# A change to a kernel

A Trainium2 kernel in Tile for eight cores. Each change is traced through the code before it is run; then its result is given, and at the end why.

## The inputs

From the reference program:

~~~python
kernel_name = 'mk_prb_d1_jaxref_r8_7d6433'
~~~

The reference program's inputs, by name, type and shape, before any split over the cores:

~~~text
L0_attn_x: bfloat16 [8, 512, 128]
L0_attn_W_Q: bfloat16 [128, 128]
L0_attn_W_K: bfloat16 [128, 128]
L0_attn_W_V: bfloat16 [128, 128]
L0_attn_W_O: bfloat16 [128, 128]
L0_ffn_Wg: bfloat16 [8, 128]
L0_ffn_W1: bfloat16 [8, 352, 128]
L0_ffn_W2: bfloat16 [8, 128, 352]
L0_ffn_W3: bfloat16 [8, 352, 128]
~~~

## The kernel

This version passes the check below.

~~~python
import math
from contextlib import ExitStack
import numpy as np
from concourse import bass, mybir
from concourse.libnrt import PhysicalAddress, get_dma_mask_from_physical, logical_to_physical_core_id
from concourse.kernels.custom_comms.mesh import tile_mesh_allgather_device
F32 = mybir.dt.float32
I32 = mybir.dt.int32
BF16 = mybir.dt.bfloat16
AF = mybir.ActivationFunctionType
ALU = mybir.AluOpType
AX = mybir.AxisListType
NT = 4
NH = 16
HD = 8
NG = 4
NE = 8
HID = 352
CAP = 192
CH = [(0, 128), (128, 128), (256, 96)]
ALL8 = ("core_a", "core_b", "hbm")
GROUPS = [list(range(8))]
STAND = 1.2
FILL = 1000
ISQ = 1.0 / math.sqrt(HD)
def input_shard_spec():
    return {
        "L0_attn_x": (ALL8, None, None),
        "L0_ffn_W1": (ALL8, None, None),
        "L0_ffn_W2": (ALL8, None, None),
        "L0_ffn_W3": (ALL8, None, None),
    }
def rope_table():
    inv = 1.0 / 10000.0 ** (np.arange(0, HD, 2, dtype=np.float32) / HD)
    t = (4 * np.arange(128)[:, None] + np.arange(4)[None, :]).astype(np.float32)
    f = t[:, :, None] * inv[None, None, :].astype(np.float32)
    cos = np.repeat(np.cos(f), 2, axis=-1)
    sin = np.repeat(np.sin(f), 2, axis=-1)
    sin[..., 0::2] *= -1.0
    p = np.arange(128)
    slot = np.stack([p, np.where(p < 64, p + 128, p - 64), p + 64], axis=1)
    return np.concatenate([np.stack([cos, sin], axis=1).reshape(128, 64), slot], axis=1).astype(np.float32)
def kernel(tc, ins, outs):
    nc = tc.nc
    x, out = ins["L0_attn_x"], outs[0]
    ET_ = mybir.EngineType
    with (
        tc.sbuf_pool(name="c", bufs=1) as cp,
        tc.sbuf_pool(name="w", bufs=2) as wk,
        tc.tile_pool(name="dr", bufs=1, space=bass.MemoryType.DRAM) as drp,
        tc.sbuf_pool(name="pt", bufs=5) as ptp,
        tc.psum_pool(name="sc", bufs=2) as scp,
        tc.psum_pool(name="av", bufs=1) as avp,
        tc.psum_pool(name="mm", bufs=3) as mmp,
        ExitStack() as order,
    ):
        order.enter_context(
            tc.manual_schedule(engines={ET_.PE, ET_.Activation, ET_.DVE, ET_.Pool})
        )
        V, G, S, T = nc.vector, nc.gpsimd, nc.scalar, nc.tensor
        def mm(shape, dt, name):
            return mmp.tile(shape, dt, tag="mm", name=name)
        xt = cp.tile([128, NT, 128], BF16, name="xt")
        nc.sync.dma_start(out=xt[:], in_=x[0].rearrange("(p i) d -> p i d", i=NT))
        wn = cp.tile([128, 4, 128], BF16, name="wn")
        gn = cp.tile([8, 128], BF16, name="gn")
        tabs = cp.tile([128, 67], F32, name="tabs")
        tab = tabs[:, 0:64].rearrange("p (a i d) -> p a i d", a=2, i=NT)
        nc.sync.dma_start(out=wn[:, 0, :], in_=ins["L0_attn_W_Q"][:, :])
        nc.scalar.dma_start(out=wn[:, 1, :], in_=ins["L0_attn_W_K"][:, :])
        nc.sync.dma_start(out=wn[:, 2, :], in_=ins["L0_attn_W_V"][:, :])
        en = cp.tile([128, 2, 3, 128], BF16, name="en")
        e2 = cp.tile([128, HID], BF16, name="e2")
        for k, nm in enumerate(["L0_ffn_W1", "L0_ffn_W3"]):
            nc.sync.dma_start(
                out=en[:, k, 0:2, :], in_=ins[nm][0, 0:256, :].rearrange("(c p) d -> p c d", p=128)
            )
            nc.sync.dma_start(out=en[0:96, k, 2, :], in_=ins[nm][0, 256:352, :])
        nc.sync.dma_start(out=e2[:], in_=ins["L0_ffn_W2"][0])
        nc.sync.dma_start(out=wn[:, 3, :], in_=ins["L0_attn_W_O"][:, :])
        ident = cp.tile([128, 128], BF16, name="ident")
        G.memset(ident[:], 0.0)
        G.affine_select(
            out=ident[:], in_=ident[:], compare_op=ALU.not_equal, fill=1.0, base=0,
            pattern=[[-1, 128]], channel_multiplier=1,
        )
        warm = cp.tile([128, 1], F32, name="warm")
        V.memset(warm[:], 0.0)
        S.activation(warm[:], warm[:], AF.Exp)
        nc.scalar.dma_start(
            out=tabs[:], in_=nc.inline_tensor(rope_table(), name="rope")[:, :]
        )
        nc.scalar.dma_start(out=gn[:], in_=ins["L0_ffn_Wg"][:, :])
        negones = cp.tile([128, 128], BF16, name="negones")
        V.memset(negones[:], -1.0)
        qp = [cp.tile([128, NT, 4, 32], BF16, name=f"qp{g}") for g in range(NG)]
        kp = [cp.tile([128, NT, 4, 32], BF16, name=f"kp{g}") for g in range(NG)]
        QT = [cp.tile([128, 2, 512], BF16, name=f"QT{g}") for g in range(NG)]
        vaug = cp.tile([128, NT, NH, 32], BF16, name="vaug")
        twice = float(np.frombuffer(np.array([0x3F803F80], np.uint32).tobytes(), np.float32)[0])
        V.memset(kp[0][:, :, :, 24:32], -1.0)
        V.memset(qp[0][:, :, :, 24:32], 0.0)
        V.memset(vaug[:, :, :, 8:32].bitcast(F32), twice)
        mhalf = cp.tile([128, NT], F32, name="mhalf")
        G.memset(mhalf[:], -0.5)
        tri = cp.tile([128, 128], BF16, name="tri")
        G.memset(tri[:], 1.0)
        G.affine_select(
            out=tri[:], in_=tri[:], compare_op=ALU.is_ge, fill=0.0, base=0,
            pattern=[[1, 128]], channel_multiplier=-1,
        )
        G.affine_select(
            out=tri[:], in_=tri[:], compare_op=ALU.not_equal, fill=-1024.0, base=0,
            pattern=[[-1, 128]], channel_multiplier=1,
        )
        A = scp.tile([128, 2, 512], F32, tag="sc", name="A")
        B = scp.tile([128, 2, 1024], BF16, tag="sc", name="B")
        pj0 = A[:, 0, 0:256].rearrange("p (i c) -> p i c", i=NT)
        wb0 = A[:, 0, 256:320]
        Av = avp.tile([128, 512], F32, tag="av", name="Av")
        def spin(n, t=None):
            for _ in range(n):
                T.matmul(Av[:, 384:512] if t is None else t, lhsT=negones[:], rhs=negones[:], start=True, stop=True)
        spin(18)
        px = mm([128, 4, 128], BF16, "px")
        for i in range(NT):
            T.transpose(px[:, i, :], xt[:, i, :], ident[:])
        xT = cp.tile([128, NT, 128], BF16, name="xT")
        S.copy(xT[:], px[:])
        st = cp.tile([128, NT, 6], F32, name="st")
        mv = cp.tile([128, NT, 2], F32, name="mv")
        for i in range(NT):
            V.bn_stats(st[:, i, :], xt[:, i, :])
        for i in range(NT):
            V.bn_aggr(mv[:, i, :], st[:, i, :])
        rs = cp.tile([128, NT], F32, name="rs")
        rs2 = cp.tile([128, NT], F32, name="rs2")
        rs2b = cp.tile([128, NT, 128], BF16, name="rs2b")
        xn = cp.tile([128, NT, 128], BF16, name="xn")
        G.tensor_scalar(rs2[:], mv[:, :, 1], 1e-5, None, op0=ALU.add)
        G.tensor_tensor(rs[:], rs2[:], mhalf[:], op=ALU.pow)
        G.tensor_tensor(rs2[:], rs[:], rs[:], op=ALU.mult)
        G.tensor_copy(rs2b[:], rs2[:].unsqueeze(2).to_broadcast([128, NT, 128]))
        WT = cp.tile([128, 392], BF16, name="WT")
        w4 = WT[:, 0:256].rearrange("p (g k c) -> p g k c", g=4, k=2)
        pw = mm([128, 2, 128], BF16, "pw")
        spin(6)
        for k in range(2):
            T.transpose(pw[:, k, :], wn[:, k, :], ident[:])
        S.copy(w4, pw[:].rearrange("p k (g c) -> p g k c", g=4))
        wvc = cp.tile([128, 128], BF16, name="wvc")
        wvs = cp.tile([128, 1], F32, name="wvs")
        rtab = cp.tile([128, 2, NT, HD], F32, name="rtab")
        V.tensor_reduce(wvs[:], wn[:, 2, :], axis=AX.X, op=ALU.add)
        V.tensor_scalar(wvs[:], wvs[:], 1.0 / 128, None, op0=ALU.mult)
        V.tensor_scalar(wvc[:], wn[:, 2, :], wvs[:, 0:1], None, op0=ALU.subtract)
        V.tensor_tensor(
            rtab[:], tab, rs[:].unsqueeze(1).unsqueeze(3).to_broadcast([128, 2, NT, HD]), op=ALU.mult
        )
        wbs = cp.tile([128, 264], F32, name="wbs")
        pp = cp.tile([128, NT, 264], F32, name="pp")
        spin(6)
        for i in range(NT):
            T.matmul(pj0[:, i, :], lhsT=xT[:, i, :], rhs=WT[:, 0:64], start=True, stop=True)
        T.matmul(wb0, lhsT=negones[:], rhs=WT[:, 0:64], start=True, stop=True)
        S.copy(wbs[:, 0:64], wb0)
        for i in range(NT):
            V.scalar_tensor_tensor(
                pp[:, i, 0:64], wbs[:, 0:64], mv[:, i, 0:1], pj0[:, i, :], op0=ALU.mult, op1=ALU.add
            )
        nq = cp.tile([128, NT, 32], F32, name="nq")
        nk = cp.tile([128, NG, NT, 4], BF16, name="nk")
        zz_ = cp.tile([128, NT, 16], F32, name="zz_")
        zi = cp.tile([128, NT, 16], I32, name="zi")
        def norms(g):
            sq = wk.tile([128, NT, 8, HD], F32, name="sq")
            P = pp[:, :, g * 64 : g * 64 + 64].rearrange("p i (h d) -> p i h d", h=8)
            o = nq[:, :, g * 8 : g * 8 + 4]
            if g == 0:
                S.activation(sq[:], P, AF.Square)
                V.tensor_reduce(nq[:, :, 0:8], sq[:], axis=AX.X, op=ALU.add)
                G.tensor_copy(nk[:, g], nq[:, :, 4:8])
                G.tensor_tensor(o, o, rs2[:].unsqueeze(2).to_broadcast([128, NT, 4]), op=ALU.mult)
                return
            G.tensor_tensor(sq[:], P, P, op=ALU.mult)
            G.tensor_tensor(sq[:, :, :, 0:4], sq[:, :, :, 0:4], sq[:, :, :, 4:8], op=ALU.add)
            G.tensor_tensor(sq[:, :, :, 0:2], sq[:, :, :, 0:2], sq[:, :, :, 2:4], op=ALU.add)
            G.tensor_tensor(nk[:, g], sq[:, :, 4:8, 0], sq[:, :, 4:8, 1], op=ALU.add)
            G.tensor_tensor(o, sq[:, :, 0:4, 0], sq[:, :, 0:4, 1], op=ALU.add)
            G.tensor_tensor(o, o, rs2[:].unsqueeze(2).to_broadcast([128, NT, 4]), op=ALU.mult)
        def ksum(g, ps):
            for i in range(NT):
                T.matmul(ps, lhsT=rs2b[:, i, :], rhs=nk[:, g, i, :], start=(i == 0), stop=(i == NT - 1))
        def standin(g, ps):
            zs = zz_[:, :, g * 4 : g * 4 + 4]
            zo = zi[:, :, g * 4 : g * 4 + 4]
            return [
                lambda: V.scalar_tensor_tensor(
                    zs, nq[:, :, g * 8 : g * 8 + 4], STAND * STAND / 512,
                    ps.unsqueeze(1).to_broadcast([128, NT, 4]), op0=ALU.mult, op1=ALU.mult,
                ),
                lambda: V.tensor_scalar(zo, zs.bitcast(I32), 0.5, 531919360.0, op0=ALU.mult, op1=ALU.add),
                lambda: V.tensor_copy(qp[g][:, :, :, 24], zo.bitcast(F32)),
            ]
        def rope(g, E, hook=lambda k: None):
            P = pp[:, :, g * 64 : g * 64 + 64].rearrange("p i (h d) -> p i h d", h=8)
            C = rtab[:, 0].unsqueeze(2).to_broadcast([128, NT, 8, HD])
            Sn = rtab[:, 1].unsqueeze(2).to_broadcast([128, NT, 8, HD])
            a = wk.tile([128, NT, 8, HD], F32, name="ra")
            b = wk.tile([128, NT, 8, HD], F32, name="rb")
            q = wk.tile([128, NT, 8, HD], F32, name="rq")
            E.tensor_tensor(b[:, :, :, 0::2], P[:, :, :, 1::2], Sn[:, :, :, 0::2], op=ALU.mult)
            E.tensor_tensor(b[:, :, :, 1::2], P[:, :, :, 0::2], Sn[:, :, :, 1::2], op=ALU.mult)
            E.tensor_tensor(a[:], P, C, op=ALU.mult)
            if g == 0:
                norms(0)
            E.tensor_tensor(q[:], a[:], b[:], op=ALU.add)
            D = S.copy if g == 0 else G.tensor_copy
            if g == 0:
                S.copy(wbs[:, 64:264], wbr)
                for i in range(NT):
                    S.mul(vaug[:, i, :, 0:8], pV[:, i, :].rearrange("p (h d) -> p h d", h=NH), rs[:, i : i + 1])
            E.tensor_copy(kp[g][:, :, :, 0:8], q[:, :, 4:8, :])
            E.tensor_copy(qp[g][:, :, :, 0:8], q[:, :, 0:4, :])
            D(kp[g][:, :, :, 8:16], q[:, :, 4:8, :])
            D(qp[g][:, :, :, 16:24], q[:, :, 0:4, :])
            hook(0)
            E.tensor_tensor(kp[g][:, :, :, 16:24], q[:, :, 4:8, :], kp[g][:, :, :, 0:8], op=ALU.subtract)
            hook(1)
            E.tensor_tensor(qp[g][:, :, :, 8:16], q[:, :, 0:4, :], qp[g][:, :, :, 0:8], op=ALU.subtract)
        pqs = {}
        def flip(g, k):
            if k == 1 and g > 0:
                t = mm([128, 2, 512], BF16, "pq")
                pqs[g, 0], pqs[g, 1] = t[:, 0], t[:, 1]
                pqs[g] = t
            for i in range(NT):
                T.transpose(
                    pqs[g, k][:, i * 128 : i * 128 + 128],
                    (qp[g], kp[g])[k][:, i].rearrange("p j c -> p (j c)"), ident[:],
                )
        pvT = B[:, 1, 512:640]
        pgT = B[:, 1, 640:648]
        T.transpose(pvT, wvc[:], ident[:])
        T.transpose(pgT, gn[:], ident[0:8, 0:8])
        spin(10)
        S.copy(WT[:, 264:392], pvT)
        S.copy(WT[:, 256:264], pgT)
        pV = mm([128, NT, 128], F32, "pV")
        for i in range(NT):
            T.matmul(pV[:, i, :], lhsT=xT[:, i, :], rhs=WT[:, 264:392], start=True, stop=True)
        wbr = Av[:, 0:200]
        T.matmul(wbr, lhsT=negones[:], rhs=WT[:, 64:264], start=True, stop=True)
        rest = []
        for i in range(NT):
            if i % 2 == 0:
                r = mm([128, 2, 200], F32, "rest")
            rest.append(r[:, i % 2, :])
            T.matmul(rest[i], lhsT=xT[:, i, :], rhs=WT[:, 64:264], start=True, stop=True)
        ET = HID * 2 + 3 * 128
        mine = cp.tile([128, ET], BF16, name="mine")
        every = cp.tile([128, NE, ET], BF16, name="every")
        pe = [B[:, 0, 0:384], B[:, 0, 384:768], B[:, 1, 0:384]]
        for k in range(2):
            for c, (o, n) in enumerate(CH):
                T.transpose(pe[k][:, o : o + n], en[0:n, k, c, :], ident[0:n, 0:n])
        for c, (o, n) in enumerate(CH):
            T.transpose(pe[2][0:n, c * 128 : c * 128 + 128], e2[:, o : o + n], ident[:])
        A0 = A[:, 0, 320:448]
        spin(9, A0)
        def centre(lo, hi, tiles=range(NT)):
            for i in tiles:
                V.scalar_tensor_tensor(
                    pp[:, i, lo:hi], wbs[:, lo:hi], mv[:, i, 0:1], rest[i][:, lo - 64 : hi - 64],
                    op0=ALU.mult, op1=ALU.add,
                )
        pqs[0, 0], pqs[0, 1] = A[:, 1, 0:256].bitcast(BF16), Av[:, 256:512].bitcast(BF16)
        ps0 = A[:, 1, 256:260]
        parts = standin(0, ps0)
        def hook(k):
            if k == 0:
                ksum(0, ps0)
            parts[k]()
        rope(0, V, hook)
        for i in range(NT):
            G.tensor_scalar(
                xn[:, i, :], xt[:, i, :], mv[:, i, 0:1], rs[:, i : i + 1], op0=ALU.subtract, op1=ALU.mult
            )
        parts[2]()
        S.copy(mine[:, 0:HID], pe[0][:, 0:HID])
        flip(0, 1)
        centre(64, 128)
        spin(4, A0)
        S.copy(QT[0][:, 1], pqs[0, 1])
        S.copy(mine[:, HID : 2 * HID], pe[1][:, 0:HID])
        flip(0, 0)
        V.tensor_copy(QT[0][:, 0], pqs[0, 0])
        S.copy(mine[:, 2 * HID : 2 * HID + 256], pe[2][:, 0:256])
        S.copy(mine[0:96, 2 * HID + 256 :], pe[2][0:96, 256:384])
        order.close()
        order.enter_context(tc.manual_schedule(engines={ET_.PE, ET_.Activation}))
        G.memset(mine[96:128, 2 * HID + 256 :], 0.0)
        tile_mesh_allgather_device(tc, every[:], mine[:], "R p f -> S p R f", replica_groups=GROUPS)
        for g in range(1, NG):
            G.memset(qp[g][:, :, :, 24:32], 0.0)
            G.memset(kp[g][:, :, :, 24:32], -1.0)
        iota = cp.tile([128, CAP], F32, name="iota")
        G.iota(iota[:], pattern=[[1, CAP]], base=0, channel_multiplier=0, allow_small_or_imprecise_dtypes=True)
        iob = cp.tile([128, CAP], BF16, name="iob")
        G.tensor_copy(iob[:], iota[:])
        ones = cp.tile([128, 128], BF16, name="ones")
        G.memset(ones[:], 1.0)
        lg = cp.tile([128, NT, NE], F32, name="lg")
        m8 = cp.tile([128, NT, 8], F32, name="m8")
        sel = cp.tile([128, NT, NE], BF16, name="sel")
        posf = cp.tile([128, NT, NE], F32, name="posf")
        ex = cp.tile([128, NT, NE], F32, name="ex")
        cwb = cp.tile([128, NT, NE], BF16, name="cwb")
        z1 = cp.tile([128, NT], F32, name="z1")
        z2 = cp.tile([128, NT], F32, name="z2")
        pos = {}
        live = {}
        posb = cp.tile([128, NT, NE], BF16, name="posb")
        def route_a():
            V.tensor_tensor(lg[:], pp[:, :, 256:264], rs[:].unsqueeze(2).to_broadcast([128, NT, NE]), op=ALU.mult)
            for i in range(NT):
                V.max(m8[:, i, :], lg[:, i, :])
            V.tensor_tensor(sel[:], lg[:], m8[:, :, 1:2].to_broadcast([128, NT, NE]), op=ALU.is_ge)
            V.tensor_tensor(ex[:], lg[:], m8[:, :, 0:1].to_broadcast([128, NT, NE]), op=ALU.subtract)
        def route_b():
            p = pos[0] = mm([128, NT, NE], F32, "pos")
            T.matmul(p[:], lhsT=tri[:], rhs=sel[:], start=True, stop=False, skip_group_check=True)
            for k in range(1, NT):
                T.matmul(
                    p[:, k:NT, :], lhsT=ones[:], rhs=sel[:, 0 : NT - k, :], start=False, stop=(k == NT - 1),
                    skip_group_check=True,
                )
            S.activation(ex[:], ex[:], AF.Exp)
        def route_c():
            V.tensor_scalar(posf[:], pos[0][:], 1024.0, None, op0=ALU.add)
            V.tensor_copy(posb[:], posf[:])
        posT = cp.tile([8, 512], BF16, name="posT")
        posB = cp.tile([128, 4, 3, 512], BF16, name="posB")
        posd = drp.tile([8, 512], BF16, name="posd")
        def spread_a():
            live["pT"] = t = mm([8, 512], BF16, "ppT")
            for i in range(NT):
                T.transpose(t[:, i * 128 : i * 128 + 128], posb[:, i, :], ident[:])
        def spread_b():
            V.tensor_copy(posT[:], live.pop("pT")[:])
            nc.sync.dma_start(out=posd[:], in_=posT[:])
            r = posd[:].rearrange("(p k) t -> k p t", k=2)
            for c, k, lo, hi in ((0, 0, 0, 128), (1, 0, 0, 64), (1, 1, 64, 128), (2, 1, 0, 128)):
                nc.sync.dma_start(
                    out=posB[lo:hi, :, c, :], in_=r[k].unsqueeze(0).to_broadcast([hi - lo, 4, 512])
                )
        def route_d(out_=None):
            V.tensor_reduce(z1[:], ex[:], axis=AX.X, op=ALU.add)
            V.tensor_tensor(ex[:], sel[:], ex[:], op=ALU.mult)
            V.tensor_reduce(z2[:], ex[:], axis=AX.X, op=ALU.add)
            V.scalar_tensor_tensor(z2[:], z1[:], 1e-20, z2[:], op0=ALU.mult, op1=ALU.add)
            V.reciprocal(z2[:], z2[:])
            V.tensor_tensor((cwb if out_ is None else out_)[:], ex[:], z2[:].unsqueeze(2).to_broadcast([128, NT, NE]), op=ALU.mult)
        okt = cp.tile([128, 74], BF16, name="okt")
        oka = cp.tile([128, 2, 64], BF16, name="oka")
        cnt = cp.tile([128, 9], F32, name="cnt")
        oki = cp.tile([1, 1], I32, name="oki")
        NOK = 128 * 74
        def count_a():
            live["n"] = t = mm([128, NE], F32, "pn")
            for i in range(NT):
                T.matmul(t[:, 0:NE], lhsT=ones[:], rhs=sel[:, i, :], start=(i == 0), stop=(i == NT - 1))
        def count_b():
            t = live.pop("n")
            V.tensor_scalar(okt[:, 64:72], t[:, 0:NE], CAP, None, op0=ALU.is_le)
            V.tensor_reduce(cnt[:, 0:1], t[:, 0:NE], axis=AX.X, op=ALU.add)
            V.tensor_scalar(okt[:, 72:73], cnt[:, 0:1], 2.0 * 128 * NT, None, op0=ALU.is_equal)
            V.tensor_reduce(cnt[:, 0:1], vaug[:, :, :, 0:8], axis=AX.XYZ, op=ALU.max, apply_absolute_value=True)
            V.tensor_scalar(okt[:, 73:74], cnt[:, 0:1], 1e3, None, op0=ALU.is_le)
        def check_a():
            r = rca[:].rearrange("p g i j -> p (g i j)")
            G.tensor_scalar(oka[:, 0], r, 1e-34, None, op0=ALU.is_ge)
            G.tensor_scalar(oka[:, 1], r, 1e32, None, op0=ALU.is_le)
            G.tensor_tensor(okt[:, 0:64], oka[:, 0], oka[:, 1], op=ALU.mult)
        def check_b():
            t = mm([1, 74], F32, "pok")
            T.matmul(t[:], lhsT=ones[:, 0:1], rhs=okt[:], start=True, stop=True)
            with nc.allow_low_precision(reason="a sum of exact small integers"):
                V.tensor_reduce(oki[:], t[:], axis=AX.X, op=ALU.add)
        oh = cp.tile([128, NT, NE, CAP], BF16, name="oh")
        xe = cp.tile([128, 4, 2, CAP], BF16, name="xe")
        ohT = cp.tile([128, 12, 512], BF16, name="ohT")
        cws = cp.tile([128, 4, 3], F32, name="cws")
        ys = cp.tile([128, 12, 128], BF16, name="ys")
        woT = cp.tile([128, 128], BF16, name="woT")
        def onehot(e, E=None):
            for i in range(NT):
                (E or V).tensor_scalar(oh[:, i, e, :], iob[:], posf[:, i, e : e + 1], None, op0=ALU.is_equal)
        def ohp(i, p):
            return oh[:, i, 2 * p : 2 * p + 2, :].rearrange("p e s -> p (e s)")
        def dispatch_a(p):
            live["d", p] = t = mm([128, 2 * CAP], F32, "pxe")
            for i in range(NT):
                T.matmul(t[:], lhsT=xn[:, i, :], rhs=ohp(i, p), start=(i == 0), stop=(i == NT - 1))
        def dispatch_b(p):
            V.tensor_copy(xe[:, p].rearrange("p e s -> p (e s)"), live.pop(("d", p))[:])
        def slotw_a(p, t):
            live["c", p] = t
            for c in range(3):
                for i in range(NT):
                    T.matmul(
                        t[:, c, :], lhsT=ohp(i, p)[:, c * 128 : c * 128 + 128],
                        rhs=cwb[:, i, 2 * p : 2 * p + 2], start=(i == 0), stop=(i == NT - 1), skip_group_check=True,
                    )
        def slotw_b(p):
            t = live.pop(("c", p))
            V.tensor_scalar(cws[:, p, 0:1], t[:, 0, 0:1], 0.5, None, op0=ALU.mult)
            V.tensor_scalar(cws[:, p, 2:3], t[:, 2, 1:2], 0.5, None, op0=ALU.mult)
            V.tensor_scalar(cws[0:64, p, 1:2], t[0:64, 1, 0:1], 0.5, None, op0=ALU.mult)
            V.tensor_scalar(cws[64:128, p, 1:2], t[64:128, 1, 1:2], 0.5, None, op0=ALU.mult)
        def turn(ch, E=None):
            (E or V).tensor_scalar(
                ohT[:, ch, :], posB[:, ch // 3, ch % 3, :], tabs[:, 64 + ch % 3 : 65 + ch % 3], None, op0=ALU.is_equal
            )
        def wo_a():
            live["w"] = t = mm([128, 128], BF16, "pwo")
            T.transpose(t[:], wn[:, 3, :], ident[:])
        def wo_b():
            V.tensor_copy(woT[:], live.pop("w")[:])
        hT = cp.tile([128, NE, 3, CAP], BF16, name="hT")
        def up(out_, col, e, c):
            o, n = CH[c]
            T.matmul(
                out_[0:n], lhsT=every[:, e, col + o : col + o + n], rhs=xe[:, e // 2, e % 2, :], start=True, stop=True
            )
        def unit_a(k, fill=0):
            p, u = k // 3, k % 3
            w = [mm([128, 512], F32, "u1"), mm([128, 512], F32, "u3")]
            t = [x[:, 0 : 2 * CAP].rearrange("p (c s) -> p c s", c=2) for x in w]
            live["u", k] = t
            for h in range(2):
                for c in range(2):
                    e, ch = (2 * p + u, c) if u < 2 else (2 * p + c, 2)
                    up(t[h][:, c, :], h * HID, e, ch)
            if u == 0:
                slotw_a(p, w[1][:, 400:406].rearrange("p (c k) -> p c k", c=3))
            for _ in range(fill):
                T.matmul(w[1][:, 408:512], lhsT=negones[:], rhs=negones[:, 0:104], start=True, stop=True)
        def unit_b(k):
            p, u = k // 3, k % 3
            n = 128 if u < 2 else 96
            h1, h3 = (t[0:n] for t in live.pop(("u", k)))
            o = hT[:, 2 * p + u, 0:2, :] if u < 2 else hT[0:96, 2 * p : 2 * p + 2, 2, :]
            th = wk.tile([128, 2, CAP], F32, name="th")
            tu = wk.tile([128, 2, CAP], BF16, name="tu")
            S.activation(th[0:n], h1, AF.Tanh, scale=0.5)
            V.scalar_tensor_tensor(tu[0:n], th[0:n], 1.0, h1, op0=ALU.add, op1=ALU.mult)
            V.tensor_tensor(o, tu[0:n], h3, op=ALU.mult)
            if u == 0:
                slotw_b(p)
        def second_a(p):
            live["y", p] = y = mm([128, 3, 128], F32, "y")
            ha, hb = hT[:, 2 * p], hT[:, 2 * p + 1]
            parts = [
                (2 * p, ha, 0, 128, 0, 0),
                (2 * p + 1, hb, 64, 128, 2, 0),
                (2 * p, ha, 128, 64, 1, 0),
                (2 * p + 1, hb, 0, 64, 1, 64),
            ]
            for e, h, s0, m, slot, pos0 in parts:
                for c, (o, n) in enumerate(CH):
                    T.matmul(
                        y[pos0 : pos0 + m, slot, :], lhsT=h[0:n, c, s0 : s0 + m],
                        rhs=every[0:n, e, 2 * HID + c * 128 : 2 * HID + c * 128 + 128],
                        start=(c == 0), stop=(c == 2),
                    )
        def second_b(p):
            V.tensor_tensor(
                ys[:, 3 * p : 3 * p + 3, :], live.pop(("y", p))[:],
                cws[:, p, :].unsqueeze(2).to_broadcast([128, 3, 128]), op=ALU.mult,
            )
        def combine(i, chs):
            for ch in chs:
                T.matmul(
                    po[i // 2][:, i % 2, :], lhsT=ohT[:, ch, i * 128 : i * 128 + 128], rhs=ys[:, ch, :],
                    start=(i % 2 == 0 and ch == 0), stop=False, skip_group_check=True,
                )
        ctx = cp.tile([128, NT, 128], BF16, name="ctx")
        steps = [(g, kc, pr) for g in range(NG) for kc in range(NT) for pr in range(2)]
        scs, avs, pts, avb, avT = {}, {}, {}, {}, {}
        def scores(s):
            g, kc, pr = steps[s]
            sc = scs[s] = scp.tile([128, 2, 512], F32, tag="sc", name="sc")
            for jj in range(2):
                j = pr * 2 + jj
                T.matmul(
                    sc[:, jj, :],
                    lhsT=QT[g][32 * j : 32 * j + 32, 1, kc * 128 : kc * 128 + 128],
                    rhs=QT[g][32 * j : 32 * j + 32, 0, :],
                    start=True, stop=True, tile_position=(32 * j, 0),
                )
        def expo(s):
            pt = pts[s] = ptp.tile([128, 2, 512], BF16, name="pt")
            S.activation(pt[:], scs.pop(s)[:], AF.Exp, scale=ISQ)
        def values(s):
            g, kc, _ = steps[s]
            if kc == 0:
                avs[g] = avp.tile([128, 512], F32, tag="av", name="avt")
            a, b = pts.pop(s - 1), pts.pop(s)
            for j in range(4):
                T.matmul(
                    avs[g][32 * j : 32 * j + 32, :], lhsT=vaug[:, kc, g * 4 + j, :], rhs=(a, b)[j // 2][:, j % 2, :],
                    start=(kc == 0), stop=(kc == NT - 1), tile_position=(0, 32 * j), skip_group_check=True,
                )
        def norm_a(g):
            avb[g] = wk.tile([128, NT, 128], BF16, name="avb")
            (S.copy if g == NG - 1 else V.tensor_copy)(avb[g][:].rearrange("p i q -> p (i q)"), avs[g][:])
        def norm_b(g):
            t = live["nt", g] = mm([128, 512], F32, "avT")
            avT[g] = t[:, 0:256].bitcast(BF16).rearrange("p (i j c) -> p i j c", i=NT, j=4)
            for i in range(NT):
                T.transpose(avT[g][:, i].rearrange("p j c -> p (j c)"), avb[g][:, i, :], ident[:])
        rca = cp.tile([128, NG, NT, 4], F32, name="rca")
        def norm_c(g):
            rc = rca[:, g]
            V.reciprocal(rc, avT[g][:, :, :, 8])
            V.tensor_tensor(
                ctx[:].rearrange("p i (h d) -> p i h d", h=NH)[:, :, g * 4 : g * 4 + 4, :],
                avT[g][:, :, :, 0:8], rc.unsqueeze(3).to_broadcast([128, NT, 4, 8]), op=ALU.mult,
            )
        plan = {u: [] for u in range(-1, 17)}
        load = {u: 0 for u in plan}
        waiting = []
        mid = {}
        def at(u, f, g=None, n=0, banks=1):
            plan[u].append((f, g, banks))
            load[u] += n
        def flush(room=3):
            while waiting and sum(w[1] for w in waiting) + room > 3:
                waiting.pop(0)[0]()
        def run(u):
            for f, g, banks in plan[u]:
                if g is None:
                    f()
                    continue
                flush(banks)
                f()
                waiting.append((g, banks))
        psg = {}
        def k_a(g):
            psg[g] = live["nt", g - 2][:, 256:260] if g > 1 else mm([128, 4], F32, "ps")[:]
            ksum(g, psg[g])
        def flip_b(g):
            V.tensor_copy(QT[g][:], pqs[g][:])
        at(-1, lambda: (centre(256, 264), route_a(), norms(1), rope(1, V)))
        at(0, lambda: (centre(128, 256), norms(2), rope(2, G)))
        at(0, route_b, route_c)
        at(0, lambda: k_a(1), lambda: [f() for f in standin(1, psg[1])])
        at(1, route_d)
        for k in range(6):
            at((1, 1, 2, 2, 4, 4)[k], lambda k=k: onehot(k))
        for g in range(1, NG):
            at(4 * g - 3, lambda g=g: (flip(g, 1), flip(g, 0)), lambda g=g: flip_b(g), 1024)
        at(3, lambda: (norms(3), rope(3, G)))
        at(6, lambda: (onehot(6, G), onehot(7, G)))
        def mid_a(g):
            norm_b(g)
            if g < 2:
                k_a(g + 2)
        def mid_b(g):
            if g < 2:
                for f in standin(g + 2, psg[g + 2]):
                    f()
            norm_c(g)
        for g in range(NG - 1):
            at(4 * g + 4, lambda g=g: mid_a(g), lambda g=g: mid_b(g), 512)
        for p, u in enumerate((2, 3, 6, 10)):
            at(u, lambda p=p: dispatch_a(p), lambda p=p: dispatch_b(p), 1536)
        at(2, spread_a, spread_b)
        at(2, wo_a, wo_b, 128)
        at(13, count_a, count_b)
        for p, u in enumerate((7, 11, 14)):
            at(u, lambda p=p: second_a(p), lambda p=p: second_b(p), 1536)
        for k in range(12):
            mid[k + 4] = k
            load[k + 4] += 768
        for ch in range(12):
            at(8 + ch // 2, lambda ch=ch: turn(ch, None if ch < 6 else G))
        def hum(n):
            t = mm([128, 128], F32, "hum")
            for _ in range(n):
                T.matmul(t[:], lhsT=negones[:], rhs=negones[:], start=True, stop=True)
        at(-1, lambda: hum(14))
        at(0, lambda: hum(10))
        at(1, lambda: hum(4))
        scores(0)
        scores(1)
        run(-1)
        LATE = 14
        for u in range(16):
            late = u in mid and u < LATE
            expo(2 * u)
            if u - 1 in mid and u - 1 < LATE:
                unit_b(mid[u - 1])
            flush()
            if u < 15:
                scores(2 * u + 2)
            if u in mid and not late:
                unit_a(mid[u], max(0, (FILL - load[u]) // 104))
            expo(2 * u + 1)
            if u in mid and not late:
                unit_b(mid[u])
            if u < 15:
                scores(2 * u + 3)
            if late:
                unit_a(mid[u], max(0, (FILL - load[u]) // 104))
            if u == 15:
                po = [scp.tile([128, 2, 512], F32, tag="sc", name="po")[:, 0, 0:256].rearrange("p (i d) -> p i d", i=2)]
                for i in (0, 1):
                    combine(i, range(0, 3))
            values(2 * u + 1)
            if u % 4 == 3:
                norm_a(u // 4)
            run(u)
        g = NG - 1
        flush()
        po.append(scp.tile([128, 2, 512], F32, tag="sc", name="po")[:, 0, 0:256].rearrange("p (i d) -> p i d", i=2))
        for i in (2, 3):
            combine(i, range(0, 3))
        norm_b(g)
        norm_c(g)
        check_a()
        for i in range(NT):
            combine(i, range(3, 6))
        second_a(3)
        pc = avp.tile([128, 4, 128], BF16, tag="av", name="pc")
        for i in range(NT):
            T.transpose(pc[:, i, :], ctx[:, i, :], ident[:])
        for i in range(NT):
            combine(i, range(6, 9))
        second_b(3)
        ctxT = cp.tile([128, NT, 128], BF16, name="ctxT")
        S.copy(ctxT[:], pc[:])
        check_b()
        for i in range(NT):
            T.matmul(
                po[i // 2][:, i % 2, :], lhsT=ctxT[:, i, :], rhs=woT[:], start=False, stop=False, skip_group_check=True
            )
        fins = [cp.tile([128, 2, 128], BF16, name=f"fin{k}") for k in range(2)]
        for k in range(2):
            for i in (2 * k, 2 * k + 1):
                combine(i, range(9, 12))
            V.tensor_tensor(fins[k][:], po[k][:], xt[:, 2 * k : 2 * k + 2, :], op=ALU.add)
        def slow():
            mxs = cp.tile([128, NT, 4, 2], F32, name="mxs")
            mx = mxs[:, :, :, 0]
            dx = mxs[:, :, :, 1]
            for g in range(NG):
                for i in range(NT):
                    for j in range(4):
                        if i == 0 and j == 0:
                            V.memset(qp[g][:, :, :, 24:26], 0.0)
                            pqs[g, 0] = mm([128, 512], BF16, "pq")[:]
                            flip(g, 0)
                            V.tensor_copy(QT[g][:, 0], pqs[g, 0])
                        t = mm([128, 512], F32, "pm")
                        T.matmul(
                            t[:], lhsT=QT[g][32 * j : 32 * j + 32, 0, i * 128 : i * 128 + 128],
                            rhs=QT[g][32 * j : 32 * j + 32, 1, :], start=True, stop=True, tile_position=(32 * j, 0),
                        )
                        V.tensor_reduce(mx[:, i, j : j + 1], t[:], axis=AX.X, op=ALU.max)
                V.tensor_copy(qp[g][:, :, :, 24], mx)
                V.tensor_tensor(dx, mx, qp[g][:, :, :, 24], op=ALU.subtract)
                V.tensor_copy(qp[g][:, :, :, 25], dx)
                pqs[g, 0] = mm([128, 512], BF16, "pq")[:]
                flip(g, 0)
                V.tensor_copy(QT[g][:, 0], pqs[g, 0])
            for s in range(32):
                scores(s)
                expo(s)
                if s % 2 == 1:
                    values(s)
                if s % 8 == 7:
                    norm_a(s // 8)
                    norm_b(s // 8)
                    norm_c(s // 8)
            pc = mm([128, 4, 128], BF16, "pc")
            for i in range(NT):
                T.transpose(pc[:, i, :], ctx[:, i, :], ident[:])
            V.tensor_copy(ctxT[:], pc[:])
            rk = cp.tile([128, NT, NE], F32, name="rk")
            rt = cp.tile([128, NT, NE], F32, name="rt")
            for e in range(NE):
                w = lg[:, :, e : e + 1].to_broadcast([128, NT, NE])
                V.tensor_tensor(rt[:], lg[:], w, op=ALU.is_gt)
                if e > 0:
                    V.tensor_tensor(
                        rt[:, :, 0:e], lg[:, :, 0:e], lg[:, :, e : e + 1].to_broadcast([128, NT, e]), op=ALU.is_ge
                    )
                V.tensor_reduce(rk[:, :, e], rt[:], axis=AX.X, op=ALU.add)
            V.tensor_scalar(sel[:], rk[:], 1.5, None, op0=ALU.is_le)
            V.tensor_tensor(ex[:], lg[:], m8[:, :, 0:1].to_broadcast([128, NT, NE]), op=ALU.subtract)
            S.activation(ex[:], ex[:], AF.Exp)
            route_d(cwf)
            px = mm([128, 4, 128], BF16, "px")
            for i in range(NT):
                T.transpose(px[:, i, :], xn[:, i, :], ident[:])
            xnT = QT[0][:, 0]
            V.tensor_copy(xnT, px[:].rearrange("p i t -> p (i t)"))
            po = mm([128, NT, 128], F32, "po")
            for i in range(NT):
                T.matmul(po[:, i, :], lhsT=ctxT[:, i, :], rhs=woT[:], start=True, stop=True)
            acc = pp[:, :, 0:128]
            V.tensor_tensor(acc, po[:], xt[:], op=ALU.add)
            for e in range(NE):
                hs = wk.tile([128, 3, 512], BF16, name="hs")
                for c, (o, n) in enumerate(CH):
                    t = scp.tile([128, 2, 512], F32, tag="sc", name="hh")
                    for k in range(2):
                        T.matmul(
                            t[0:n, k, :], lhsT=every[:, e, k * HID + o : k * HID + o + n], rhs=xnT,
                            start=True, stop=True,
                        )
                    S.activation(hs[0:n, c, :], t[0:n, 0, :], AF.Silu)
                    V.tensor_tensor(hs[0:n, c, :], hs[0:n, c, :], t[0:n, 1, :], op=ALU.mult)
                y = mm([128, NT, 128], F32, "y")
                for i in range(NT):
                    for c, (o, n) in enumerate(CH):
                        T.matmul(
                            y[:, i, :], lhsT=hs[0:n, c, i * 128 : i * 128 + 128],
                            rhs=every[0:n, e, 2 * HID + c * 128 : 2 * HID + c * 128 + 128],
                            start=(c == 0), stop=(c == 2),
                        )
                for i in range(NT):
                    V.scalar_tensor_tensor(
                        acc[:, i, :], y[:, i, :], cwf[:, i, e : e + 1], acc[:, i, :], op0=ALU.mult, op1=ALU.add
                    )
            for k in range(2):
                V.tensor_copy(fins[k][:], acc[:, 2 * k : 2 * k + 2, :])
        order.close()
        cwf = cp.tile([128, NT, NE], F32, name="cwf")
        rv = nc.values_load(oki[:], min_val=0, max_val=NOK)
        with tc.If(rv < NOK, preferred_fallthrough_block=False):
            slow()
        lands = [cp.tile([128, 8, 256], BF16, name=f"land{k}") for k in range(2)]
        o4 = out[:, :, :].rearrange("b (p i) d -> p b (i d)", i=NT)
        with tc.collective(replica_groups=GROUPS, shared_outs=[t[:] for t in lands], sems=4) as cc:
            for arm in tc.SwitchCoreId([ET_.Pool, ET_.SP, ET_.Activation]):
                rank = arm.logical % 8
                phys = [
                    logical_to_physical_core_id(arm.logical - rank + r, arm.node_id_4, trn_type="TRN2") for r in range(8)
                ]
                src = [t[:].rearrange("p i d -> p (i d)") for t in fins]
                if rank:
                    to = PhysicalAddress.from_phys(phys[0], node_id=arm.node_id_4)
                    for k in range(2):
                        cc.remote_dma(
                            lands[k][:, rank, :], src[k], remote_sem=cc.sems[2 * k + (rank >= 4)],
                            pid=to.pnc, routing_id=to.rid, dma_engine_mask=get_dma_mask_from_physical(phys[rank], phys[0]),
                        )
                    continue
                for k in range(2):
                    nc.sync.dma_start(out=o4[:, 0, k * 256 : k * 256 + 256], in_=src[k])
                cc.wait_entry_barrier(synchronizes=[t[:] for t in lands])
                for k in range(2):
                    for f, rs in enumerate((slice(1, 4), slice(4, 8))):
                        n = sum(
                            get_dma_mask_from_physical(phys[r], phys[0]).bit_count() for r in range(rs.start, rs.stop)
                        )
                        cc.wait_inc(cc.sems[2 * k + f], n, acquire=[lands[k][:, rs, :]])
                        (nc.sync, nc.scalar)[f].dma_start(
                            out=o4[:, rs, k * 256 : k * 256 + 256], in_=lands[k][:, rs, :]
                        )
~~~

## The check

Each version is built for the chip and then run in the instruction-level simulator with its race detector on. The run must end, and the outputs must be finite and agree with the reference within bounds. A version can fail by a data race, a semaphore race, a deadlock, NaN or inf, wrong values, a read of memory that it has not written, or a refusal by the build. The simulator fills memory that was never written with NaN and refuses most reads of bytes that still belong to an earlier tile. Tile gives a tile its slot at its first write; tiles of one tag take their slots in the order in which the code first writes them, while other ready work may be reordered; a deadlock over slots is found when the kernel is built. The race detector takes semaphore waits and drains, with what follows from them, as order. Queue order serves between TensorE's matmuls and transposes, except in the row-tile case below; on another engine it does not order a compute instruction's write after an earlier compute instruction's read, whatever the distance. It also counts as data races, when nothing orders them, two engines on one PSUM bank and 32-partition quadrant, reads included; two matmuls from different row tiles of one tiling mode into one bank and quadrant; and two Pool instructions in which different Q7 cores both read or both write the same 16 partitions, the cores being counted from each operand's start partition. A wait on an engine's compute instruction covers its earlier compute instructions. Most reads of SBUF or PSUM bytes last written under another tensor's name are refused, padding included.

## Change 1, to the kernel above

~~~diff
--- before.py
+++ after.py
@@ -446,18 +446,21 @@
                 slotw_a(p, w[1][:, 400:406].rearrange("p (c k) -> p c k", c=3))
             for _ in range(fill):
                 T.matmul(w[1][:, 408:512], lhsT=negones[:], rhs=negones[:, 0:104], start=True, stop=True)
+            n = 128 if u < 2 else 96
+            h3s = live["m", k] = wk.tile([128, 2, CAP], BF16, name="h3s")
+            V.tensor_copy(h3s[0:n], t[1][0:n])
+            if u == 0:
+                slotw_b(p)
         def unit_b(k):
             p, u = k // 3, k % 3
             n = 128 if u < 2 else 96
-            h1, h3 = (t[0:n] for t in live.pop(("u", k)))
+            h1 = live.pop(("u", k))[0][0:n]
             o = hT[:, 2 * p + u, 0:2, :] if u < 2 else hT[0:96, 2 * p : 2 * p + 2, 2, :]
             th = wk.tile([128, 2, CAP], F32, name="th")
+            S.activation(th[0:n], h1, AF.Tanh, scale=0.5)
             tu = wk.tile([128, 2, CAP], BF16, name="tu")
-            S.activation(th[0:n], h1, AF.Tanh, scale=0.5)
             V.scalar_tensor_tensor(tu[0:n], th[0:n], 1.0, h1, op0=ALU.add, op1=ALU.mult)
-            V.tensor_tensor(o, tu[0:n], h3, op=ALU.mult)
-            if u == 0:
-                slotw_b(p)
+            V.tensor_tensor(o, tu[0:n], live.pop(("m", k))[0:n], op=ALU.mult)
         def second_a(p):
             live["y", p] = y = mm([128, 3, 128], F32, "y")
             ha, hb = hT[:, 2 * p], hT[:, 2 * p + 1]
@@ -605,15 +608,13 @@
             flush()
             if u < 15:
                 scores(2 * u + 2)
-            if u in mid and not late:
+            if u in mid:
                 unit_a(mid[u], max(0, (FILL - load[u]) // 104))
             expo(2 * u + 1)
             if u in mid and not late:
                 unit_b(mid[u])
             if u < 15:
                 scores(2 * u + 3)
-            if late:
-                unit_a(mid[u], max(0, (FILL - load[u]) // 104))
             if u == 15:
                 po = [scp.tile([128, 2, 512], F32, tag="sc", name="po")[:, 0, 0:256].rearrange("p (i d) -> p i d", i=2)]
                 for i in (0, 1):
~~~

### Trace

1. Hunks in order.
 - `unit_a`: adds `n`, a `wk` tile `h3s` [128,2,192] BF16 (2 slots, 768 B each), a DVE copy of `t[1][0:n]` out of the `u3` bank, and `slotw_b(p)` when `u == 0`.
 - `unit_b`: keeps only the `u1` view; the second multiply takes `live.pop(("m", k))[0:n]`; `slotw_b` leaves; the `tu` tile() call follows the Tanh.
 - Main loop: `unit_a` for late trips (u = 4..13) moves from after `scores(2u+3)` to before `expo(2u+1)`.

2. Names. In `unit_a`, `n` is assigned after the `up` and fill loops and is not used before that there; `up` has its own `n`. `live["u", k]` still holds a list, so `[0][0:n]` is the h1 view. `live["c", p]` is set by `slotw_a` under the same `u == 0`, before `slotw_b` pops it. Each `("m", k)` is set once and popped once. `late` still guards the `unit_b` call.

3. Does the copy read only written bytes? For u = 0 or 1, `up` uses c = 0, 1, so 128 rows of both halves are written. For u = 2, ch = 2 and `out_[0:n]` covers 96 rows; the copy takes `t[1][0:n]` with n = 96, and `unit_b` reads 96 rows of `h3s`. Shapes [n,2,192] match `o` and `tu`. Slot columns 400:406 and fill columns 408:512 lie outside 0:384.

4. Is the new operand mix legal? The copy has one PSUM input (fp32, DVE) and an SBUF bf16 output. The multiply now has two SBUF inputs, `tu` and `h3s`, both starting at partition 0, so the different-quadrant hang that the Trainium skill describes (VectorE: DVE Perf Modes) does not arise. No accumulation is involved.

5. Can PE and DVE meet in the `u3` bank? The copy is traced after the fill matmuls, and `slotw_b` reads the same tile; Tile tracks both as dependencies on PE writes to that bank. Fill matmuls with start=True clear bits, not data, as the Trainium skill says (PSUM), and the `slotw_a` groups have finished by then. ACT reads only `u1`; the DVE read of `u1` needs `th`, so it follows Tanh. No pair is left unordered.

6. Slots of tag `mm` (3).
 - Trip u = 4: `flush()` empties `waiting`, then `unit_a(0)` takes two slots; `run(4)` takes one for `avT`. Total three.
 - Trip u = 5: `unit_b(0)` finishes `u1`; `u3` is finished by the copy and `slotw_b`; `flush()` runs `mid_b(0)`; `unit_a(1)` takes two, and the flip takes the third.
 - Trip u = 13: the same, with `count_a` as the one tile.
 - Trips 14 and 15: `unit_b` follows in the same trip, before `second_a(2)` in run(14).
 Every release needed lies earlier in the traced code than the write needing it.

7. Could the earlier PE position make a cycle? PE order at u = 4 becomes scores(10), unit_a(0), scores(11). `expo(9)` needs scores(9), issued in the previous trip, so ACT does not need unit_a to proceed. scores(11) needs the slot that expo(9) frees. `unit_a(0)` needs `every` from the all-gather, `xe` and `cwb`; none of these waits on scores(11). Tanh of k is traced after expo(2u+2), whose scores precede unit_b. No wait points forward.

8. Are the inputs of the moved `unit_a` ready? xe for p = 0, 1, 2, 3 is dispatched at u = 2, 3, 6, 10; its copies are flushed by the next trip's `flush()`, at 3, 4, 7, 11. First uses are at 4, 7, 10, 13. `cwb` comes from `route_d` at u = 1. Nothing between the old and new places writes these.

9. `h3s` slots: unit_b(k) reads before unit_a(k+1) writes in every late trip, and in the same trip at 14 and 15. Two slots suffice. Growth is 1536 B per partition. The largest tiles (`every` 17 KiB; `oh`, `ohT` and `posB` 12 KiB each) leave the total far below about 208 KiB.

10. Does the moved `slotw_b` disturb `cws`? Each p has its own columns, written once per p at u = 4, 7, 10, 13 and read by `second_b(p)` at 7, 11, 14 and the tail, later in the trace.

11. Values: h3 gains one rounding to bf16 before a product that is stored as bf16 anyway. That is a relative error of at most about 2^-9 per factor, comparable with the roundings of `tu` and `hT`.

12. Nothing found fails. The riskiest new access is the DVE read of the `u3` bank between PE bursts; `V.tensor_copy(h3s[0:n], t[1][0:n])`, traced after the fill loop on a tracked tile, closes it. What remains is a small doubt over tolerance. The forecast is a pass.

Verdict before the run: it passes the check (chance of passing: 91 in 100).

### Result

The version passed the check.

## Why change 1 passed

A near version was refused by the build:

~~~text
AssertionError: scalar_tensor_tensor: in0 and in1 cannot both be in PSUM; an instruction reads at most one non-scalar input from PSUM (copy one to SBUF first)
~~~

From that version to this one:

~~~diff
--- before.py
+++ after.py
@@ -448,6 +448,6 @@
                 T.matmul(w[1][:, 408:512], lhsT=negones[:], rhs=negones[:, 0:104], start=True, stop=True)
             n = 128 if u < 2 else 96
-            tu = live["m", k] = wk.tile([128, 2, CAP], F32, name="tu")
-            V.scalar_tensor_tensor(tu[0:n], t[0][0:n], -100.0, t[1][0:n], op0=ALU.max, op1=ALU.mult)
+            h3s = live["m", k] = wk.tile([128, 2, CAP], BF16, name="h3s")
+            V.tensor_copy(h3s[0:n], t[1][0:n])
             if u == 0:
                 slotw_b(p)
@@ -459,5 +459,7 @@
             th = wk.tile([128, 2, CAP], F32, name="th")
             S.activation(th[0:n], h1, AF.Tanh, scale=0.5)
-            V.scalar_tensor_tensor(o, th[0:n], 1.0, live.pop(("m", k))[0:n], op0=ALU.add, op1=ALU.mult)
+            tu = wk.tile([128, 2, CAP], BF16, name="tu")
+            V.scalar_tensor_tensor(tu[0:n], th[0:n], 1.0, h1, op0=ALU.add, op1=ALU.mult)
+            V.tensor_tensor(o, tu[0:n], live.pop(("m", k))[0:n], op=ALU.mult)
         def second_a(p):
             live["y", p] = y = mm([128, 3, 128], F32, "y")
~~~

The change moves the read of the `u3` bank out of `unit_b`: h3 must reach SBUF inside `unit_a`, and the final product must still be formed. The easiest place to break is the VectorE operand rule. At most one non-scalar input of an instruction may come from PSUM; the near version's message states this, and the Trainium skill's PSUM page says a second one would be read as zeros.

The near version wrote `V.scalar_tensor_tensor(tu[0:n], t[0][0:n], -100.0, t[1][0:n], op0=ALU.max, op1=ALU.mult)`, whose two tensors are the `u1` and `u3` banks, and the build refused it with "in0 and in1 cannot both be in PSUM". Here `V.tensor_copy(h3s[0:n], t[1][0:n])` reads one bank. The later `V.scalar_tensor_tensor(tu[0:n], th[0:n], 1.0, h1, ...)` has only `h1` in PSUM, and the last multiply takes `tu` and `h3s`, both in SBUF.

The copy is traced after the `up`, `slotw_a` and fill matmuls on a tracked tile, so Tile orders it behind them. The earlier `unit_a` in late trips still finds its slots: `unit_b` of the previous trip and `flush()` stand before it.

On a chip. No chip run of this version is shown, and a pass in the simulator leaves that open.

The trace in hindsight. The forecast was right. Step 4 decided it: the copy has one PSUM input and the multiply has two SBUF inputs. It did not spell out that the middle `scalar_tensor_tensor` has only `h1` in PSUM.

Step 5 holds: `slotw_a` runs only where u == 0 and is issued before the fill matmuls, and on other units there are no such groups.

Step 6 holds: `flip(3, k)` runs at 9, so `count_a` is the one tile in run(13), and "Total three" at u = 4 is right.

Step 10 is false in "at 7, 11, 14": those are the trips of `second_a(p)`, and `second_b(p)` waits for the next trip's `flush()`, at 8, 12 and 15. It is still later than the writes, so the conclusion stands.

Step 11 is false in "at most about 2^-9": bf16 has 8 significant bits, so one rounding to nearest errs by up to about 2^-8.

The result settles step 12's tolerance doubt.

To carry over. When a VectorE instruction is regrouped around matmul outputs, count the tensor inputs of each new instruction that lie in PSUM: at most one may, and the other needs a copy to SBUF first.
